# A change to a kernel

A Trainium2 kernel in raw Bass. Each change is traced through the code before it is run; then its result is given, and at the end why.

## The inputs

From the reference program:

~~~python
kernel_name = 'mk_xattn_ffn_d1_seqx_r8_4c5127'
~~~

The reference program's inputs, by name, type and shape:

~~~text
x: float32 [32, 64, 256]
ctx_2048: float32 [32, 64, 256]
L0_xattn_ln_w: float32 [256]
L0_xattn_ln_b: float32 [256]
L0_xattn_wq: float32 [2048, 256]
L0_xattn_wq_scale: float32 []
L0_xattn_q_in_scale: float32 [256]
L0_xattn_wqx: float32 [2048, 256]
L0_xattn_wqx_scale: float32 []
L0_xattn_qx_in_scale: float32 [256]
L0_xattn_wk: float32 [1024, 256]
L0_xattn_wk_scale: float32 []
L0_xattn_k_in_scale: float32 [256]
L0_xattn_wv: float32 [1024, 256]
L0_xattn_wv_scale: float32 []
L0_xattn_v_in_scale: float32 [256]
L0_xattn_w_kv_x: float32 [2048, 256]
L0_xattn_qln_w: float32 [128]
L0_xattn_qln_b: float32 [128]
L0_xattn_kln_w: float32 [128]
L0_xattn_kln_b: float32 [128]
L0_xattn_qxln_w: float32 [128]
L0_xattn_qxln_b: float32 [128]
L0_xattn_kxln_w: float32 [128]
L0_xattn_kxln_b: float32 [128]
L0_xattn_wproj: float32 [256, 4096]
L0_xattn_proj_w_scale: float32 []
L0_xattn_proj_in_scale: float32 []
L0_xattn_proj_smooth: float32 [4096]
L0_ffn_router_w: float32 [256, 8]
L0_ffn_w1: float32 [8, 256, 1024]
L0_ffn_w2: float32 [8, 512, 256]
L0_ffn_w_gate: float32 [256, 1024]
L0_ffn_w_up: float32 [256, 1024]
L0_ffn_w_down: float32 [1024, 256]
~~~

## The kernel

This version passes the check below. Parts that the changes do not touch are left out, as marked.

~~~python
from contextlib import ExitStack
import concourse.bass as bass
from concourse import mybir
F32 = mybir.dt.float32
F16 = mybir.dt.float16
BF16 = mybir.dt.bfloat16
U16 = mybir.dt.uint16
U32 = mybir.dt.uint32
I32 = mybir.dt.int32
ALU = mybir.AluOpType
ACT = mybir.ActivationFunctionType
AX = mybir.AxisListType
RADD = bass.bass_isa.ReduceOp.add
RMAX = bass.bass_isa.ReduceOp.max
P = 128
B, S, H = 32, 64, 256
T = B * S
NT = T // P
KT = H // P
# ... lines 20 to 22 left out
BANK = 512
# ... lines 24 to 26 left out
GU = 4
# ... lines 28 to 35 left out
E, F, SF = 8, 512, 1024
FK = F // P
ET = (2 * T + E * (P - 1)) // P
TURN = 4
CODE = 8
# ... lines 41 to 43 left out
ROW = 2 * H + 4
# ... lines 45 to 52 left out
C_LNW, C_LNB, C_INS, C_HLN, C_SMOOTH, C_WS, C_PROJ = 0, 2, 4, 12, 20, 52, 56
NCOL = 58
JQ, JQX, JK, JV = 0, 1, 2, 3
HLN_Q, HLN_QX, HLN_K, HLN_KX = 0, 1, 2, 3
def build(nc, x, ctxT, cols, w_all, wprojT,
# ... lines 58 to 60 left out
    with ExitStack() as top:
        def sb(name, shape, dt, stack=top, side=None):
            return stack.enter_context(nc.sbuf_tensor(name, shape, dt, side=side))
# ... lines 64 to 72 left out
        ident16 = sb("ident16", [P, P], F16)
        xbuf = nc.dram_tensor("xbuf", [ET * P, ROW // 2], U32, kind="Internal").ap()
        wsum = sb("wsum", [P, NPC], F32)
        rw = sb("rw", [P, KT, E], F32)
        st3 = sb("st3", [P, 6], F32)
        mv3 = sb("mv3", [P, 2], F32)
        ve3 = sb("ve3", [P, 1], F32)
        rs3 = sb("rs3", [P, 1], F32)
        zero = sb("zero", [P, ROW], F16)
        n3 = zero[:, 0:2 * H].bitcast(F32)
        rowbuf = nc.dram_tensor("rowbuf", [P, NT, H], U32, kind="Internal").ap()
        ones = sb("ones", [P, P], F32)
        nst = sb("nst", [P, PIECE], F32)
        rw16 = sb("rw16", [P, KT, 2 * E], F16)
        upow = sb("upow", [P, NJ], F32)
        wjob, whalf, wshift, wroot, ainv, wsc = (sb(n, [P, NJ], F32)
# ... lines 89 to 91 left out
        xhl = sb("xhl", [P, 2, KT, T], F16, dense, "right")
# ... lines 93 to 95 left out
        xq_all = sb("xq", [P, RING, KT, 4, P], F16, attn)
# ... lines 97 to 107 left out
        names = ("share_set aT_done aTh_done aTl_done wst_in1 wst_in0 cscaled w16_in0 "
# ... lines 109 to 113 left out
                 "mx_done sum_done rc_done clip_done pool_var pool_ve pool_pw ve3 rs3 rw_in zero_set xbuf_zero "
                 "iota_done a_done ones_set before_set mv3_done n3_done xT_done t3_done router_done both_done "
                 "rank_done xl_done gap_done egap_done route_step st3_done xn_done xnh_done scattered wl_done "
# ... lines 117 to 123 stand in the diff
                eng.wait_ge(s[name], count)
        def flat(ap):
            return ap.rearrange("p a b -> p (a b)")
        def row(ap, i):
            return flat(ap[:, bass.ds(i, 1), :])
        banks = top.enter_context(ExitStack())
        with ExitStack() as ph:
            cmat = sb("cmat", [P, P], F32, ph)
            xr = sb("xr", [P, 2 * H], F16, ph)
            cmat16 = sb("cmat16", [P, P], F16, ph)
# ... lines 134 to 166 left out
            prob = sb("prob", [P, 2, GU * 2, S], F32, ph)
# ... lines 168 to 177 left out
            b_o = [bank(f"b_o{n}", banks) for n in range(2)]
# ... lines 179 to 247 left out
            def store_rows(sp, t):
                sp.wait_ge(s["xn_done"], t + 1)
                sp.dma_start(rowbuf[:, t, :], xr[:, :].bitcast(U32)).then_inc(s["row_out"], 16)
            def attention_sync(sp):
                sp.dma_start(col[:, :], cols).then_inc(s["cols_in"], 16)
                sp.dma_start(x_sb[:, 0:4, :], x_t[:, 0:4, :]).then_inc(s["x_in0"], 16)
                sp.wait_ge(s["v16_in1"], 16)
                sp.dma_start(cstage, ctxT).then_inc(s["ctx_in"], 16)
                for c in range(1, 4):
                    sp.dma_start(x_sb[:, 4 * c:4 * c + 4, :], x_t[:, 4 * c:4 * c + 4, :]).then_inc(s[f"x_in{c}"], 16)
                for g in (2, 3):
                    for m in (0, 3):
                        n = wide_index(g, m)
                        sp.dma_start(w32[n], group_rows(g, m)).then_inc(s[f"w32_in{n}"], 16)
                sp.dma_start(rw[:, :, :], router.rearrange("(k p) e -> p k e", p=P)).then_inc(s["rw_in"], 16)
                sp.wait_ge(s["zero_set"], 2)
                with sp.Fori(0, ET) as t:
                    sp.dma_start(xbuf[bass.ts(t, P), :], zero[:, :].bitcast(U32)).then_inc(s["xbuf_zero"], 16)
                sp.wait_ge(s["wc_done"], 8 * 4)
                for n in range(NPC):
                    after(sp, "wsq_done", n)
                    sp.dma_start(nst[:, :], ffw[n, :, :]).then_inc(s["nst_in"], 16)
                    if n % 2 and n > 2:
                        store_rows(sp, n // 2 - 1)
            def pe_project(c):
                def step(pe, N):
                    i, r = SLOTS[N]
                    n, kind, u = 4 * N + c, r // 2, r % 2
# ... lines 276 to 279 left out
                    at = (u, 2 + 2 * u, 3 + 2 * u, 6 + u)[c] * BANK
# ... lines 281 to 397 left out
            def act_raw(c):
                def step(act, N):
# ... lines 400 to 402 left out
                    if c < NN:
                        after(act, "norm_done", NN * N + c - 2 * NN + 1)
                        act.activation(raw[:, r % 2, c, :], bk, ACT.Copy).then_inc(s["raw_done"], 1)
                    else:
# ... lines 407 to 409 left out
                        act.activation(dst, bk, ACT.Copy, scale=unit[:, j:j + 1]).then_inc(s["raw_done"], 1)
                return step
            def act_tev(c):
                def step(act, N):
                    r = SLOTS[N][1]
                    kind = r // 2
# ... lines 416 to 419 left out
                    at = C_HLN + 2 * ((HLN_K if c == 0 else HLN_Q) + kind)
                    act.activation(flat(dst), b_tr[:, :], ACT.Identity, scale=col[:, at:at + 1],
                                   bias=col[:, at + 1:at + 2]).then_inc(s["tev_done"], 1)
# ... lines 423 to 428 left out
            def act_weight_squares(act, N):
# ... lines 430 to 432 left out
                act.wait_ge(s["nst_in"], 16 * n + 16)
                act.activation(nst[:, :], nst[:, :], ACT.Square, accum_out=wsum[:, n:n + 1])\
                    .then_inc(s["wsq_done"], 1)
            def act_rows(act, t, part):
                if part == 1:
                    act.wait_ge(s["n3_pool"], t + 1)
                    after(act, "t3_done", t)
                    after(act, "row_out", 16 * t)
                    act.activation(xr[:, 0:H], n3, ACT.Copy, scale=XS).then_inc(s["xnh_done"], 1)
                if part == 2:
                    act.wait_ge(s["t3_done"], t + 1)
                    act.activation(xhl[:, :, :, bass.ts(t, P)], b_t[:, :, :, :], ACT.Copy).then_inc(s["xh_done"], 1)
            def act_ptev(act, N):
# ... lines 446 to 448 left out
                act.activation(flat(probT[:, r % 2, :, :]), b_pt[:, :], ACT.Copy).then_inc(s["ptev_done"], 1)
# ... lines 450 to 481 left out
            def dve_sum(dve, N):
                r = SLOTS[N][1]
                dve.wait_ge(s["exp_done"], N + 1)
                dve.tensor_reduce(sm[:, r % 2, :], prob[:, r % 2, :, :], axis=AX.X, op=ALU.add).then_inc(s["sum_done"], 1)
# ... lines 486 to 545 left out
            def act_token(act, t, part):
# ... lines 547 to 550 left out
                for k in range(KT):
                    act.activation(lnT[:, k, :], b_pt[:, k * P:(k + 1) * P], ACT.Identity,
                                   scale=col[:, C_LNW + k:C_LNW + k + 1], bias=col[:, C_LNB + k:C_LNB + k + 1])\
# ... lines 554 to 562 left out
            def dve_scale_chain(dve, n, at, sums):
                dve.wait_ge(s["wtot_done"], n + 1)
                dve.tensor_scalar(whalf[:, at], sums, 0.5, TINY * TINY, ALU.mult, ALU.max).then_inc(s["wsc_step"], 1)
# ... lines 566 to 572 left out
                dve.tensor_scalar(upow[:, at], wroot[:, at], ROOT_UP, None, ALU.mult).then_inc(s["wsc_step"], 1)
                dve.wait_ge(s["wsc_step"], 5 * n + 4)
                dve.reciprocal(ainv[:, at], upow[:, at]).then_inc(s["wsc_step"], 1)
                dve.wait_ge(s["wsc_step"], 5 * n + 5)
                dve.tensor_scalar(wsc[:, at], ainv[:, at], WTOP, None, ALU.mult).then_inc(s["wsc_done"], 1)
# ... lines 578 to 592 left out
            def pool_rstd(q):
                def step(pool, N):
                    r = SLOTS[N][1]
                    kind = r // 2
# ... lines 597 to 614 left out
                        .then_inc(s["rs_done"], 1)
                return step
            def pool_rows(pool, t, part):
                if part:
                    return
                if isinstance(t, int) and t == 0:
                    pool.wait_ge(s["xbuf_zero"], 16 * ET)
                after(pool, "xn_done", t)
                pool.wait_ge(s["mv3_done"], t + 1)
                pool.tensor_tensor(ve3[:, :], mv3[:, 1:2], epsc[:, 0:1], ALU.add).then_inc(s["ve3"], 1)
                pool.wait_ge(s["ve3"], t + 1)
                pool.tensor_tensor(rs3[:, :], ve3[:, :], neghalf[:, 0:1], ALU.pow).then_inc(s["rs3"], 1)
                pool.wait_ge(s["rs3"], t + 1)
                pool.tensor_scalar(n3, x_sb[:, t, :], mv3[:, 0:1], rs3[:, 0:1], ALU.subtract, ALU.mult).then_inc(s["n3_pool"], 1)
            def attention_tensor(pe, tail):
                def weights(g, *units):
# ... lines 631 to 648 left out
                def shared_sums():
                    pe.wait_ge(s["wjob_done"], 1)
                    pe.wait_ge(s["ptev_done"], SHARED_SLOT + 1)
                    pe.matmul(b_sum[:, 0:3], ones[:, :], wjob[:, 0:3], start=True, stop=True).then_inc(s["wtot_done"], 1)
# ... lines 653 to 694 left out
            def attention_scalar(act, tail):
                def high(g, *units):
                    for n in units:
# ... lines 698 to 703 left out
                        act.activation(w_hi[gi // KB][:, k, bass.ts(gi % KB, BANK)], b_w[u % len(b_w)][:, :], ACT.Copy,
                                       scale=wscale[:, k, bass.ds(gi, 1)]).then_inc(s["whi_done"], 1)
                def squares(n):
# ... lines 707 to 719 left out
                def context_high(n):
                    act.wait_ge(s["wscale_done"], 2)
                    act.activation(ctx_part(ctxh, n), ctx_source(n), ACT.Copy, scale=nsc[:, 1:2]).then_inc(s["ctxh_done"], 1)
# ... lines 723 to 778 left out
            def attention_vector(dve, tail):
# ... lines 780 to 820 left out
                def statistics(c):
# ... lines 822 to 825 left out
                    for t in range(4 * c, 4 * c + 4):
                        dve.wait_ge(s["st_done"], t + 1)
                        dve.bn_aggr(mv[:, t, :], st1[:, t % 4, :]).then_inc(s["mv_done"], 1)
                def low(g, *units):
# ... lines 830 to 863 left out
                def router_weights():
# ... lines 865 to 867 left out
                    dve.scalar_tensor_tensor(rw16[:, :, E:2 * E], rw[:, :, :], nsc[:, 2:3], rw16[:, :, 0:E],
                                             ALU.mult, ALU.subtract).then_inc(s["rw16_done"], 1)
                def shared_scales():
                    dve.wait_ge(s["wsq_done"], 6)
# ... lines 872 to 886 left out
                dve.wait_ge(s["rstd_done"], 1)
# ... lines 888 to 946 left out
            def attention_gpsimd(pool):
# ... lines 948 to 950 left out
                def token_rstd(c):
                    at = slice(4 * c, 4 * c + 4)
                    pool.wait_ge(s["mv_done"], 4 * c + 4)
                    pool.tensor_scalar(var12[:, at], mv[:, at, 1], 1.0 + EPS, EPS * EPS, ALU.mult, ALU.add)\
                        .then_inc(s["ln_step"], 1)
                    pool.wait_ge(s["ln_step"], c + 1)
                    pool.tensor_tensor(rstd12[:, at], var12[:, at], neghalf[:, at], ALU.pow).then_inc(s["rstd_done"], 1)
# ... lines 958 to 969 left out
                pool.affine_select(out=ident[:, :], in_=ident[:, :], compare_op=ALU.not_equal, fill=1.0, base=0,
                                   pattern=[[-1, P]], channel_multiplier=1)
                pool.affine_select(out=cmat[:, :], in_=cmat[:, :], compare_op=ALU.not_equal, fill=1.0 - 1.0 / D, base=0,
                                   pattern=[[-1, P]], channel_multiplier=1).then_inc(s["consts"], 1)
# ... lines 974 to 980 left out
                    load16(1, m)
                for g in (2, 3):
                    for m in (1, 2):
                        pool.wait_ge(s["wc_done"], unit_number(0, 2 * (g - 2) + m - 1, KT - 1) + 1)
                        load16(g, m)
                pool.memset(zero[:, :], 0.0).then_inc(s["zero_set"], 1)
                pool.wait_ge(s["zero_set"], 1)
                pool.iota(zero[:, 2 * H:2 * H + 2].bitcast(I32), pattern=[[0, 1]], base=T, channel_multiplier=1)\
                    .then_inc(s["zero_set"], 1)
                run_slots(pool, [(3, pool_rstd(0)), (3, pool_rstd(1)), (ROWS, pool_rows)],
                          {1: lambda: (token_rstd(1), output_weights(0)), 2: lambda: output_weights(1), 3: lambda: output_weights(2), 4: lambda: (output_weights(3), token_rstd(2), token_rstd(3))}, {})
        attn.close()
        moe = top.enter_context(ExitStack())
        pos = sb("pos", [P, 2, NT], U32, moe)
        ecode = sb("ecode", [P, -(-ET // CODE)], I32, moe)
        esteps = sb("esteps", [P, ecode.shape[1]], I32, moe)
        ehot = sb("ehot", [P, ET, E], F32, moe)
        w1h = sb("w1h", [P, E, KT * 2 * F], F16, moe)
        w1l = sb("w1l", [P, E, KT * 2 * F], F16, moe)
        w2h = sb("w2h", [P, E, FK * H], F16, moe)
        w2l = sb("w2l", [P, E, FK * H], F16, moe)
        ug, uu, uy = (sb(n, [P, ET], F32, moe) for n in ("ug", "uu", "uy"))
        x_rows = xbuf.rearrange("(t p) d -> p t d", p=P)
        with ExitStack() as ph:
            NGT = T // BANK
            NF = SF // P
            NS = NGT * NF
            FIRST = 4 * NT - 2
            JOIN = 4 * NT + 4 - FIRST
# ... lines 1010 to 1012 left out
            place0, place1, place2 = (shared_place(w) for w in (w1l[:, E - 2, :], w2h[:, E - 1, :], w2l[:, E - 1, :]))
# ... lines 1014 to 1030 left out
            base = sb("base", [P, E], F32, ph)
            base2 = sb("base2", [P, E], F32, ph)
            posf = sb("posf", [P, 2, NT], F32, ph)
            eidx = sb("eidx", [P, ET], F32, ph)
            eidx7 = sb("eidx7", [P, ecode.shape[1] * CODE], F32, ph)
            estep = sb("estep", [P, ecode.shape[1] * CODE], F32, ph)
# ... lines 1037 to 1045 left out
            ah = [sb(f"ah{n}", [P, BANK], F16, ph, "right") for n in range(AB)]
            al = [sb(f"al{n}", [P, BANK], F16, ph, "right") for n in range(AB)]
            xn = sb("xn", [P, NT, ROW], F16, ph, "right")
            own = xn[:, :, 2 * H:2 * H + 2].bitcast(I32)
            share = xn[:, :, 2 * H + 2:ROW].bitcast(F32)
            tmp, tmp2 = (w[:, E - 1, 0:2 * ET * E].bitcast(F32).rearrange("p (t e) -> p t e", e=E) for w in (w1h, w1l))
            up1, up1i, up2, uy0 = (w1h[:, E - 2, 2 * n * ET:2 * (n + 1) * ET].bitcast(F32) for n in range(4))
            b_g, b_u, b_y = (b_pj[0], b_tr), (b_pj[1], b_sc), b_o
            gh = [sb(f"gh{n}", [P, KT * P], F16, ph) for n in range(2)]
            gl = [sb(f"gl{n}", [P, KT * P], F16, ph) for n in range(2)]
            uys = sb("uys", [P, ET], F32, ph)
# ... lines 1057 to 1063 stand in the diff
            PIECE_SLOTS = (6, 7, 9, 10) + tuple(range(12, 19)) + (19, 19) + tuple(range(20, 25)) + (25, 25) + tuple(range(26, 30))
            assert len(PIECE_SLOTS) == NPC - 6
            def pieces_at(n):
                return [6 + k for k in range(NPC - 6) if PIECE_SLOTS[k] == n]
            def xrow(t):
                return xn[:, t % NT, :]
# ... lines 1070 to 1075 left out
            def piece(n):
                at = stage[n % 3][:, :], s[f"wst_in{n % 3}"], 16 * (n // 3) + 16
                if n < 4:
                    j, half = n % 2, slice(n // 2 * SF // 2, (n // 2 + 1) * SF // 2)
# ... lines 1080 to 1090 left out
            def act_piece(act, n):
                (src, came, count), j, high, low = piece(n)
                act.wait_ge(came, count)
                act.activation(high, src, ACT.Copy, scale=wsc[:, j:j + 1]).then_inc(s["wh_done"], 1)
# ... lines 1095 to 1100 left out
            def store_group(sp, g):
                sp.wait_ge(s["x2_done"], 2 * g + 2)
                sp.dma_start(out_t[:, 4 * g:4 * g + 4, :], x_sb[:, 4 * g:4 * g + 4, :]).then_inc(s["x_out"], 16)
            @block.sync
            def _(sp):
                attention_sync(sp)
                sp.wait_ge(s["proj_done"], 4 * (4 * NT - 2))
                for n in range(NPC):
                    if n == 2:
                        sp.wait_ge(s["wsq_done"], NPC)
                    after(sp, "wl_done", n - 2)
                    sp.dma_start(stage[n % 3][:, :], ffw[n, :, :]).then_inc(s[f"wst_in{n % 3}"], 16)
                    if n == 4:
                        store_rows(sp, NT - 2)
                    if n == 6:
                        store_rows(sp, NT - 1)
                        sp.wait_ge(s["row_out"], 16 * NT)
                        sp.wait_ge(s["proj_done"], 16 * NT)
                        sp.dma_start(xn[:, :, 0:2 * H].bitcast(U32), rowbuf).then_inc(s["rows_in"], 16)
                    if n in OUT_PIECES:
                        store_group(sp, OUT_PIECES.index(n))
                sp.wait_ge(s["scattered"], 16 * 2 * NT)
                for q in range(-(-ET // TURN)):
                    if q == NT // TURN:
                        store_group(sp, NGT - 1)
                    if q >= NT // TURN:
                        sp.wait_ge(s["y_out"], 16 * (TURN * q - NT + TURN))
                    a, b = TURN * q, min(TURN * q + TURN, ET)
                    sp.dma_start(xn[:, a % NT:a % NT + b - a, :].bitcast(U32), x_rows[:, a:b, :]).then_inc(s[f"xg_in{q % 4}"], 16)
            @block.gpsimd
            def _(pool):
# ... lines 1132 to 1135 left out
                pool.iota(iota_i[:, :], pattern=[[1, ET]], base=0, channel_multiplier=0).then_inc(s["iota_done"], 1)
                pool.affine_select(out=before, in_=ones[:, :], compare_op=ALU.is_gt, fill=0.0, base=0,
                                   pattern=[[1, P]], channel_multiplier=-1).then_inc(s["before_set"], 1)
                pool.wait_ge(s["before_set"], 1)
                pool.wait_ge(s["rows_in"], 16)
                pool.wait_ge(s["pos_done"], 1)
                for slot in range(2):
# ... lines 1143 to 1145 left out
                    for t in range(NT):
                        pool.wait_ge(s["gu_done"], (NT * slot + t) // 2 + 14)
                        pool.indirect_dma_start(xbuf[:, :],
                                                bass.IndirectOffsetOnAxis(ap=pos[:, slot, t:t + 1], axis=0),
                                                xn[:, t, :].bitcast(U32), None).then_inc(s["scattered"], 16)
# ... lines 1151 to 1153 left out
                pool.wait_ge(s["steps_set"], 1)
# ... lines 1155 to 1162 left out
                for t in range(ET):
                    if t % TURN == 0:
# ... lines 1165 to 1167 left out
                        pool.wait_ge(s["ysb_done"], t + 1)
                    else:
                        apart = landed(t)
                        pool.wait_ge(s["ysb_done"], t + 1)
                        pool.wait_ge(s["y_out"], apart)
                    pool.indirect_dma_start(out[:, :], bass.IndirectOffsetOnAxis(ap=xrow(t)[:, 2 * H:2 * H + 2].bitcast(I32), axis=0),
                                            xrow(t)[:, 0:2 * H].bitcast(F32), None, compute_op=ALU.add).then_inc(s["y_out"], 16)
                pool.wait_ge(s["y_out"], 16 * ET)
            @block.tensor
            def _(pe):
                def gather_T(t):
                    if t % TURN == 0:
                        pe.wait_ge(s[f"xg_in{t // TURN % 4}"], 16 * (t // NT + 1))
                    after(pe, "gl_done", t)
                    for k in range(2 * KT):
                        last = pe.transpose(b_x[:, k * P:(k + 1) * P], xrow(t)[:, k * P:(k + 1) * P], ident16[:, :])
                    last.then_inc(s["gT_done"], 1)
                def first(t, e):
                    n = t % 2
                    pe.wait_ge(s["gl_done"], t + 1)
                    if t < 2:
                        pe.wait_ge(s["a_done"], NS - 1 + t)
                    after(pe, "ea_done", t - 1)
                    for k in range(KT):
                        for m, (xx, w) in enumerate(((gh, w1h), (gh, w1l), (gl, w1h))):
                            for c, o in enumerate((b_g[n], b_u[n])):
                                at = k * 2 * F + c * F
                                last = pe.matmul(o[:, :], xx[n][:, k * P:(k + 1) * P],
# ... lines 1196 to 1201 stand in the diff
                    after(pe, "aTl_done", t)
                    for m, a in enumerate((ah, al)):
                        for c in range(FK):
                            last = pe.transpose(b_a[:, m, c * P:(c + 1) * P], a[n][:, c * P:(c + 1) * P], ident16[:, :])
                    last.then_inc(s["aT_done"], 1)
                def second(t, e):
                    n = t % 2
# ... lines 1209 to 1218 stand in the diff
                codes = []
                def load_codes():
                    pe.wait_ge(s["codes_set"], 1)
                    held = [pe.alloc_register(f"code{n}") for n in range(ecode.shape[1])]
                    pe.reg_load(held, ecode[0:1, :])
                    codes.extend(bass.RuntimeValue.of_register_unchecked(reg, min_val=0, max_val=E ** CODE - 1) for reg in held)
                def expert(t):
                    reg = pe.alloc_register(f"expert{t}")
                    pe.reg_mov(reg, codes[t // CODE] // E ** (t % CODE) % E)
                    return bass.RuntimeValue.of_register_unchecked(reg, min_val=0, max_val=E - 1)
                def gather(t):
                    return lambda: gather_T(t)
                es = []
# ... lines 1232 to 1245 left out
                def up_part(c, g, f):
                    n = NF * g + f
                    w, b = ((sw[0], b_g), (sw[1], b_u))[c]
                    for k in range(KT):
                        for m, (part, xx) in enumerate(((0, xh), (0, xl), (1, xh))):
                            last = pe.matmul(b[f % 2][:, :], w[part][:, k * SF + f * P:k * SF + (f + 1) * P],
                                             xx[:, k, g * BANK:(g + 1) * BANK],
                                             start=(k == 0 and m == 0), stop=(k == KT - 1 and m == 2))
                    if c:
                        last.then_inc(s["gu_done"], 1)
                def up(pe, g, f):
# ... lines 1257 to 1264 stand in the diff
                        if n == 0:
                            pe.wait_ge(s["xh_done"], 4)
                            pe.wait_ge(s["raw_done"], 16 * NT)
# ... lines 1268 to 1280 stand in the diff
                    n = NF * g + f
                    pe.wait_ge(s["al_done"], n + 1)
# ... lines 1283 to 1289 left out
                    for t in range(4):
                        for m, (a, part) in enumerate(((ah, 0), (ah, 1), (al, 0))):
# ... lines 1292 to 1301 left out
                def expert_sums():
                    pe.wait_ge(s["wjob_done"], 2)
                    pe.wait_ge(s["x1_done"], NT)
                    pe.matmul(b_wt, ones[:, :], wjob[:, 3:NJ], start=True, stop=True).then_inc(s["wtot_done"], 1)
# ... lines 1306 to 1308 left out
                tail = {}
                for n in range(JOIN + 1):
                    tail[FIRST - 1 + n, "project 0"] = first_gate(n)
                    tail[FIRST - 1 + n, "project 1"] = first_up(n)
                tail[FIRST + 3, "project 3"] = downs(0)
                tail[FIRST + 4, "first transposes"] = expert_sums
                tail[FIRST + 4, "project 3"] = downs(1, 2)
                tail[FIRST + 5, "project 3"] = downs(3, 4)
                attention_tensor(pe, tail)
                run_slots3(pe, [(1, up, "up"), (-1, down, "down")], {
# ... lines 1319 to 1333 stand in the diff
                    n = t % 2
                    act.wait_ge(s["gT_done"], t + 1)
                    after(act, "eh_done", t - 1)
# ... lines 1337 to 1343 stand in the diff
                    n = t % 2
                    act.wait_ge(s["ea_done"], t + 1)
                    after(act, "aT_done", t - 1)
                    act.activation(ah[n][:, :], a32[n][:, :], ACT.Copy).then_inc(s["eah_done"], 1)
                def high_T(t):
                    n = t % 2
                    act.wait_ge(s["aT_done"], t + 1)
                    after(act, "ey_done", t - 1)
# ... lines 1352 to 1358 stand in the diff
                    high_x(1)
                    gate_x(0)
                    split(0)
                    high_x(2)
                    gate_x(1)
                    split(1)
                    high_T(0)
                def gap_exp():
                    act.wait_ge(s["gap_done"], 1)
                    act.activation(egap[:, :], gap[:, :], ACT.Exp, scale=us[:, 4:5]).then_inc(s["egap_done"], 1)
                def gate(act, g, f):
# ... lines 1370 to 1372 left out
                    act.activation(sg[f % 2][:, :], b_g[f % 2][:, :], ACT.Silu, scale=us[:, 0:1]).then_inc(s["sg_done"], 1)
                def weights(act, g, f):
                    for n in pieces_at(NF * g + f):
                        act_piece(act, n)
                def high(act, g, f):
                    n = NF * g + f
                    act.wait_ge(s["a_done"], n + 1)
                    after(act, "ys_done", n - AB + 1)
                    act.activation(ah[f % AB][:, :], a32[f % 2][:, :], ACT.Copy).then_inc(s["ah_done"], 1)
# ... lines 1382 to 1389 left out
                tail = {(FIRST - 3, "tokens"): shared(0), (FIRST - 2, "raw 1"): shared(1), (FIRST - 1, "raw 3"): units_known}
                for n in range(JOIN):
                    tail[FIRST + n, "first eviction" if n else "raw 1"] = lambda n=n: gate(act, 0, n)
                    tail[FIRST + n, "rows"] = lambda n=n: high(act, 0, n)
                for n in range(2, 6):
                    tail[FIRST - 2 + n, "tokens"] = shared(n)
# ... lines 1396 to 1413 stand in the diff
                def link(ins):
                    steps[0] += 1
                    ins.then_inc(s["route_step"], 1)
                    dve.wait_ge(s["route_step"], steps[0])
                def expert_scales():
                    dve.wait_ge(s["wsq_done"], NPC)
# ... lines 1420 to 1425 left out
                def choose():
# ... lines 1427 to 1430 left out
                    link(dve.tensor_tensor(logits, b_lg[:, :, 0:E], logits, ALU.add))
                    for t in range(NT):
# ... lines 1433 to 1440 stand in the diff
                    dve.tensor_copy(idxf[:, :, :], idx8[:, :, 0:2]).then_inc(s["route_step"], 1)
                    steps[0] += 1
                    dve.wait_ge(s["iota_done"], 1)
                    link(dve.tensor_copy(iota_f[:, :], iota_i[:, :]))
# ... lines 1445 to 1447 left out
                    link(last)
                    dve.tensor_tensor(both, hot[0], hot[1], ALU.add).then_inc(s["both_done"], 1)
                def scores():
                    dve.wait_ge(s["egap_done"], 1)
                    link(dve.tensor_scalar(den[:, :], egap[:, :], 1.0, None, ALU.add))
# ... lines 1453 to 1463 left out
                def expert_scans():
# ... lines 1465 to 1473 left out
                def rows():
# ... lines 1475 to 1484 left out
                def tiles():
# ... lines 1486 to 1491 left out
                def codes():
                    def digit(n):
                        return eidx7[:, n:ecode.shape[1] * CODE:CODE]
                    link(dve.tensor_copy(codef[CODE - 1][:, :], digit(CODE - 1)))
                    for n in range(CODE - 2, -1, -1):
                        link(dve.scalar_tensor_tensor(codef[n][:, :], codef[n + 1][:, :], float(E), digit(n),
                                                      ALU.mult, ALU.add))
                    dve.tensor_copy(ecode[:, :], codef[0][:, :]).then_inc(s["codes_set"], 1)
                    link(dve.tensor_tensor(ehot[:, :, :], iota_f[:, 0:E].unsqueeze(1).to_broadcast([P, ET, E]),
                                           eidx7[:, 0:ET].unsqueeze(2).to_broadcast([P, ET, E]), ALU.is_equal))
                def landings():
                    def digit(n):
# ... lines 1504 to 1512 stand in the diff
                                                      ALU.mult, ALU.add))
                    dve.tensor_copy(esteps[:, :], stepf[0][:, :]).then_inc(s["steps_set"], 1)
                def expert_units():
# ... lines 1516 to 1521 left out
                def expert_units_end():
# ... lines 1523 to 1530 left out
                def low(dve, g, f):
# ... lines 1532 to 1535 left out
                def product(dve, g, f):
                    n = NF * g + f
                    dve.wait_ge(s["sg_done"], n + 1)
                    after(dve, "al_done", n - 1)
                    dve.scalar_tensor_tensor(a32[f % 2][:, :], b_u[f % 2][:, :], us[:, 1:2], sg[f % 2][:, :],
                                             ALU.mult, ALU.mult).then_inc(s["a_done"], 1)
# ... lines 1542 to 1544 left out
                def low_x(t):
                    n = t % 2
                    dve.wait_ge(s["gh_done"], t + 1)
                    dve.tensor_copy(gl[n][:, :], b_x[:, H:2 * H]).then_inc(s["gl_done"], 1)
                    dve.tensor_tensor(uys[:, t:t + 1], uy[:, t:t + 1],
                                      xrow(t)[:, 2 * H + 2:ROW].bitcast(F32), ALU.mult)
# ... lines 1551 to 1556 stand in the diff
                def split(t):
                    n = t % 2
                    dve.wait_ge(s["eah_done"], t + 1)
                    dve.scalar_tensor_tensor(al[n][:, :], a32[n][:, :], 1.0, ah[n][:, :], ALU.mult, ALU.subtract)\
                        .then_inc(s["eal_done"], 1)
                def low_T(t):
                    n = t % 2
                    dve.wait_ge(s["aTh_done"], t + 1)
                    dve.tensor_copy(aTl[n][:, :], b_a[:, 1, :]).then_inc(s["aTl_done"], 1)
# ... lines 1566 to 1584 left out
                def counts_and_scans():
                    counts()
                    tile_scans()
                tail = {(FIRST - 2, "token norm"): shared(0), (FIRST - 2, "squares 2"): shared(1),
                        (FIRST + 2, "tokens"): expert_scales}
# ... lines 1590 to 1618 stand in the diff
    from concourse.bass_utils import run_bass_kernel_spmd as run
    def tr(a):
        return np.ascontiguousarray(np.asarray(a).T)
    def columns(name):
        return np.asarray(inputs[name]).reshape(-1, P).T
# ... lines 1624 to 1648 left out
    dense = [half for pair in zip(halves(w_gate), halves(w_up)) for half in pair]
    experts = [part for e in range(E) for part in (pieces(w1[e]), pieces(w2[e]))]
    arrays["router_w"] = np.ascontiguousarray(inputs["L0_ffn_router_w"])
    arrays["ffw"] = np.ascontiguousarray(np.concatenate([np.stack(dense), pieces(w_down)] + experts))
    nc = bacc.Bacc("TRN2", target_bir_lowering=False, num_devices=1)
    args = [nc.dram_tensor(f"in_{n}", v.shape, mybir.dt.from_np(v.dtype), kind="ExternalInput").ap()
            for n, v in arrays.items()]
    out = nc.dram_tensor("out_0", (T + P, H), F32, kind="ExternalOutput").ap()
    build(nc, *args, out)
    r = run(nc, [{f"in_{n}": v for n, v in arrays.items()}], core_ids=[0])
    return np.ascontiguousarray(r.results[0]["out_0"][:T]).reshape(B, S, H)
~~~

## The check

Each version is built for the chip and then run in the instruction-level simulator with its race detector on. The run must end, and the outputs must be finite and agree with the reference within bounds. A version can fail by a data race, a semaphore race, a deadlock, NaN or inf, wrong values, a read of memory that it has not written, or a refusal by the build. The simulator fills memory that was never written with NaN and refuses most reads of bytes that still belong to an earlier tile.

## Change 1, to the kernel above

~~~diff
--- before.py
+++ after.py
@@ -117,7 +117,7 @@
                  "wsc_step wsc_done wh_done al_done x2_done us_done sg_done ah_done ys_done "
                  "gu_done ysb_done gT_done y_out gl_done ea_done eh_done eal_done ey_done gh_done esg_done "
                  "eah_done units_done unit_step x_out counts_read ctx_2048 pos_done wjob_done "
-                 "wsq_done wtot_done nst_in wst_in2 x ln_step mv_done rstd_done x_in0 x_in1 x_in2 x_in3 n3_pool rw16_done row_out rows_in codes_set steps_set xg_in0 xg_in1 xg_in2 xg_in3").split()
+                 "wsq_done wtot_done nst_in wst_in2 x ln_step mv_done rstd_done x_in0 x_in1 x_in2 x_in3 n3_pool rw16_done row_out rows_in codes_set steps_set eg_done xg_in0 xg_in1 xg_in2 xg_in3").split()
         s = {n: sem(n) for n in names}
         def after(eng, name, count):
             if not (isinstance(count, int) and count <= 0):
@@ -1057,7 +1057,7 @@
             aTh, aTl = ah[2:4], al[2:4]
             b_a = b_pt[:, :].bitcast(F16).rearrange("p (m c) -> p m c", m=2)
             b_x = b_acc[:, :].bitcast(F16)[:, 0:2 * H]
-            b_ey = b_o[0][:, 0:H]
+            b_ey = [b[:, 0:H] for b in b_o]
             b_rank, b_tot = (b_acc[:, n * P:(n + 1) * P] for n in range(2))
             b_wt = b_acc[:, 0:NJ - 3]
             block = ph.enter_context(nc.Block())
@@ -1196,6 +1196,18 @@
                                                  w[:, bass.ds(e, 1), at:at + F].rearrange("p a b -> p (a b)"),
                                                  start=(k == 0 and m == 0), stop=(k == KT - 1 and m == 2))
                     last.then_inc(s["eh_done"], 1)
+                def first_end(t, e):
+                    n = t % 2
+                    pe.wait_ge(s["gl_done"], t + 1)
+                    after(pe, "ea_done", t - 1)
+                    for c, (o, name) in enumerate(((b_g[n], "eg_done"), (b_u[n], "eh_done"))):
+                        for k in range(KT):
+                            for m, (xx, w) in enumerate(((gh, w1h), (gh, w1l), (gl, w1h))):
+                                at = k * 2 * F + c * F
+                                last = pe.matmul(o[:, :], xx[n][:, k * P:(k + 1) * P],
+                                                 w[:, bass.ds(e, 1), at:at + F].rearrange("p a b -> p (a b)"),
+                                                 start=(k == 0 and m == 0), stop=(k == KT - 1 and m == 2))
+                        last.then_inc(s[name], 1)
                 def product_T(t):
                     n = t % 2
                     pe.wait_ge(s["eal_done"], t + 1)
@@ -1209,10 +1221,10 @@
                     pe.wait_ge(s["aTl_done"], t + 1)
                     if t == 0:
                         pe.wait_ge(s["x2_done"], 2 * NGT)
-                    after(pe, "ysb_done", t)
+                    after(pe, "ysb_done", t - 1)
                     for c in range(FK):
                         for m, (a, w) in enumerate(((aTh, w2h), (aTh, w2l), (aTl, w2h))):
-                            last = pe.matmul(b_ey, a[n][:, c * P:(c + 1) * P],
+                            last = pe.matmul(b_ey[n], a[n][:, c * P:(c + 1) * P],
                                              w[:, bass.ds(e, 1), c * H:(c + 1) * H].rearrange("p a b -> p (a b)"),
                                              start=(c == 0 and m == 0), stop=(c == FK - 1 and m == 2))
                     last.then_inc(s["ey_done"], 1)
@@ -1257,8 +1269,9 @@
                     n = NF * g + f
                     if f == 0:
                         pe.wait_ge(s["xh_done"], 4 * g + 4)
+                    after(pe, "sg_done", n - 1)
+                    up_part(0, g, f)
                     after(pe, "a_done", n - 1)
-                    up_part(0, g, f)
                     up_part(1, g, f)
                 def first_gate(n):
                     def run():
@@ -1268,13 +1281,14 @@
                         if n == 1:
                             pe.wait_ge(s["tev_done"], NN * 4 * NT)
                         pe.wait_ge(s["wl_done"], 2 if n < 4 else 4)
-                        after(pe, "a_done", n - 1)
+                        after(pe, "sg_done", n - 1)
                         up_part(0, 0, n)
                     return run
                 def first_up(n):
                     def run():
                         if n == 1:
                             pe.wait_ge(s["sub_done"], 4 * NT)
+                        after(pe, "a_done", n - 1)
                         up_part(1, 0, n)
                     return run
                 def down(pe, g, f):
@@ -1319,15 +1333,18 @@
                     (6, "up"): last_routes, (10, "up"): ranks, (20, "up"): load_codes,
                     (31, "up"): gather(0), (31, "down"): begin, (32, "down"): begin_end,
                 })
-                for t in range(ET):
-                    if t + 2 < ET:
-                        first(t + 2, es[t + 2])
-                    if t + 3 < ET:
-                        gather_T(t + 3)
-                        es.append(expert(t + 3))
+                for t in range(ET - 3):
+                    first(t + 2, es[t + 2])
+                    gather_T(t + 3)
+                    es.append(expert(t + 3))
                     second(t, es[t])
-                    if t + 1 < ET:
-                        product_T(t + 1)
+                    product_T(t + 1)
+                first_end(ET - 1, es[ET - 1])
+                product_T(ET - 2)
+                second(ET - 3, es[ET - 3])
+                product_T(ET - 1)
+                second(ET - 2, es[ET - 2])
+                second(ET - 1, es[ET - 1])
             @block.scalar
             def _(act):
                 def high_x(t):
@@ -1337,7 +1354,10 @@
                     act.activation(gh[n][:, :], b_x[:, 0:H], ACT.Copy).then_inc(s["gh_done"], 1)
                 def gate_x(t):
                     n = t % 2
-                    act.wait_ge(s["eh_done"], t + 1)
+                    if t < ET - 1:
+                        act.wait_ge(s["eh_done"], t + 1)
+                    else:
+                        act.wait_ge(s["eg_done"], 1)
                     act.activation(sg[n][:, :], b_g[n][:, :], ACT.Silu, scale=ug[:, t:t + 1])\
                         .then_inc(s["esg_done"], 1)
                 def split(t):
@@ -1352,7 +1372,7 @@
                     act.activation(aTh[n][:, :], b_a[:, 0, :], ACT.Copy).then_inc(s["aTh_done"], 1)
                 def output(t):
                     act.wait_ge(s["ey_done"], t + 1)
-                    act.activation(xrow(t)[:, 0:2 * H].bitcast(F32), b_ey, ACT.Copy, scale=uys[:, t:t + 1])\
+                    act.activation(xrow(t)[:, 0:2 * H].bitcast(F32), b_ey[t % 2], ACT.Copy, scale=uys[:, t:t + 1])\
                         .then_inc(s["ysb_done"], 1)
                 def begin():
                     act.wait_ge(s["units_done"], 1)
@@ -1396,18 +1416,21 @@
                 attention_scalar(act, tail)
                 act.wait_ge(s["wsc_done"], 2)
                 run_slots3(act, [(0, gate, "gate"), (0, weights, "weights"), (0, high, "high")],
-                           {(8, "high"): gap_exp, (31, "gate"): lambda: high_x(0)})
+                           {(8, "gate"): gap_exp, (31, "gate"): lambda: high_x(0)})
                 begin()
-                for t in range(ET):
-                    if t + 2 < ET:
-                        gate_x(t + 2)
-                    if t + 3 < ET:
-                        high_x(t + 3)
-                    if t + 2 < ET:
-                        split(t + 2)
+                for t in range(ET - 3):
+                    gate_x(t + 2)
+                    high_x(t + 3)
+                    split(t + 2)
                     output(t)
-                    if t + 1 < ET:
-                        high_T(t + 1)
+                    high_T(t + 1)
+                gate_x(ET - 1)
+                high_T(ET - 2)
+                split(ET - 1)
+                output(ET - 3)
+                high_T(ET - 1)
+                output(ET - 2)
+                output(ET - 1)
             @block.vector
             def _(dve):
                 steps = [0]
@@ -1433,8 +1456,8 @@
                         last = dve.max(top8[:, t, :], logits[:, t, :])
                     link(last)
                     dve.tensor_tensor(gap[:, :], top8[:, :, 1], top8[:, :, 0], ALU.subtract).then_inc(s["gap_done"], 1)
-                def indices():
-                    for t in range(NT):
+                def indices(half):
+                    for t in range(NT // 2 * half, NT // 2 * (half + 1)):
                         last = dve.max_index(idx8[:, t, :], top8[:, t, :], logits[:, t, :])
                     link(last)
                 def marks():
@@ -1504,9 +1527,7 @@
                         return estep[:, n:ecode.shape[1] * CODE:CODE]
                     dve.memset(estep[:, 0:1], 0.0)
                     dve.memset(estep[:, ET:ecode.shape[1] * CODE], 0.0)
-                    link(dve.tensor_tensor(estep[:, 1:ET], eidx[:, 1:ET], eidx[:, 0:ET - 1], ALU.is_gt))
-                    link(dve.scalar_tensor_tensor(estep[:, 1:ET], eidx[:, 1:ET], float(E), estep[:, 1:ET],
-                                                  ALU.is_ge, ALU.max))
+                    link(dve.tensor_tensor(estep[:, 1:ET], eidx7[:, 1:ET], eidx7[:, 0:ET - 1], ALU.is_gt))
                     link(dve.tensor_copy(stepf[CODE - 1][:, :], digit(CODE - 1)))
                     for n in range(CODE - 2, -1, -1):
                         link(dve.scalar_tensor_tensor(stepf[n][:, :], stepf[n + 1][:, :], float(E), digit(n),
@@ -1551,6 +1572,8 @@
                 def product_x(t):
                     n = t % 2
                     dve.wait_ge(s["esg_done"], t + 1)
+                    if t == ET - 1:
+                        dve.wait_ge(s["eh_done"], ET)
                     after(dve, "eal_done", t - 1)
                     dve.scalar_tensor_tensor(a32[n][:, :], b_u[n][:, :], uu[:, t:t + 1], sg[n][:, :],
                                              ALU.mult, ALU.mult).then_inc(s["ea_done"], 1)
@@ -1590,29 +1613,30 @@
                 for n in range(JOIN):
                     if n:
                         tail[FIRST + n, "token norm"] = lambda n=n: low(dve, 0, n - 1)
-                    tail[FIRST + n, "norm 0"] = lambda n=n: product(dve, 0, n)
+                    tail[FIRST + n, ("prob", "squares 1", "squares 1", "norm 0", "norm 0", "norm 0")[n]] = lambda n=n: product(dve, 0, n)
                 for n in range(2, 6):
                     tail[FIRST - 2 + n, "rows"] = shared(n)
                 tail[FIRST + 4, "squares 1"] = expert_scales_end
                 attention_vector(dve, tail)
                 run_slots3(dve, [(-2, outputs, "outputs"), (-1, low, "low"), (0, product, "product"),
                                  (0, weights_low, "weights")], {
-                    (7, "weights"): choose, (8, "weights"): indices, (9, "weights"): marks,
-                    (10, "weights"): scores, (11, "weights"): counts_and_scans,
-                    (12, "weights"): expert_scans, (13, "weights"): rows, (14, "weights"): tiles,
-                    (15, "weights"): codes, (16, "weights"): expert_units, (17, "weights"): expert_units_end, (18, "weights"): landings,
+                    (7, "product"): choose, (8, "low"): lambda: indices(0), (9, "low"): lambda: indices(1),
+                    (9, "product"): marks, (11, "low"): scores, (12, "low"): counts_and_scans,
+                    (13, "low"): expert_scans, (14, "low"): rows, (15, "low"): tiles,
+                    (16, "low"): codes, (18, "low"): expert_units, (19, "low"): landings,
+                    (20, "low"): expert_units_end,
                     (31, "product"): first_low, (32, "low"): begin,
                 })
                 begin_end()
-                for t in range(ET):
-                    if t + 2 < ET:
-                        product_x(t + 2)
-                    if t + 3 < ET:
-                        low_x(t + 3)
-                    if t + 2 < ET:
-                        split(t + 2)
-                    if t + 1 < ET:
-                        low_T(t + 1)
+                for t in range(ET - 3):
+                    product_x(t + 2)
+                    low_x(t + 3)
+                    split(t + 2)
+                    low_T(t + 1)
+                product_x(ET - 1)
+                low_T(ET - 2)
+                split(ET - 1)
+                low_T(ET - 1)
 def kernel(**inputs):
     import numpy as np
     import concourse.bacc as bacc
~~~

### Trace

1. Diff in order.
- Semaphore `eg_done` is added.
- `b_ey` becomes two views, one per `b_o` bank.
- `first_end` is new: gate matmuls bump `eg_done`, up matmuls bump `eh_done`.
- `second` waits `ysb_done` at t-1 instead of t and writes `b_ey[n]`.
- `up`, `first_gate` and `first_up`: the gate half waits `sg_done`, the up half waits `a_done`.
- The last three PE tiles are reordered.
- `gate_x` waits `eg_done` on the last tile, and `output` reads `b_ey[t % 2]`.
- `gap_exp` moves to (8,"gate"), and the ACT ending is reordered.
- `indices` is split in halves.
- `landings` compares `eidx7` and loses the `is_ge` term.
- `product_x` gains an `eh_done` wait.
- DVE tail keys and routing positions move, and the DVE ending is reordered.

2. Constants. T=2048, NT=16, ET=(4096+1016)//128=39, NGT=4, NF=8, NS=32, FIRST=62, JOIN=6. The pieces number 6+8*3=30, so NPC-6=24, which matches the 24 entries in `PIECE_SLOTS`.

3. Does `eg_done` exist before use? It is in `names`, and `s` is built from that list. One increment occurs, in `first_end`, and the only wait is `eg_done` at 1. The total number of semaphores lies in omitted lines; one more is a small growth.

4. Output banks. `second(t)` writes `b_o[t%2]`. Its last reader is `output(t-2)`, and `ysb_done` >= t-1 means outputs 0..t-2 are done. For t=2 the count is 1, so output(0) is done; for t=20 it is 19; for t=38 it is 37, so output(36) is done. Earlier dense use of `b_o[1]`: `second(0)` waits `x2_done` at 8, the full count of all four groups, and `second(1)` follows on PE. ACT reading one bank while PE writes the other is not a collision under the Trainium skill's "PSUM — Partial Sum Buffer" page, which bases collisions on bank × quadrant.

5. Dense pipeline. `b_g[f%2]` at unit n was last read by `gate(n-2)`; `sg_done` >= n-1 covers it (n=10: gates 0..8). `b_u` and `sg` were last read by `product(n-2)`; `a_done` >= n-1 now precedes the up half. Can `gate(n)` overwrite `sg` early? `gu_done` comes from the up half, issued after `a_done`, so the gate's data dependence on unit n carries that order; its wait line itself is omitted. `first(0)` and `first(1)` still wait `a_done` 31 and 32, covering both bank pairs.

6. PE ending. The loop covers t=0..35: first up to 37, gather up to 38, second up to 35, product_T up to 36. `es` has index 38 by then. Next: first_end(38), product_T(37), second(36), product_T(38), second(37), second(38). Each tile appears once. `eh_done` reaches 39.

7. Banks in `first_end(38)`. It waits `gl_done` 39 and `ea_done` 37, so product_x(36), hence gate_x(36), finished with pair 0. `gate_x(38)` waits `eg_done` 1 and reads `b_g[0]` while PE fills `b_u[0]`: `b_pj[0]` and `b_pj[1]`, separate entries whose allocation is omitted. `product_x(38)` waits `esg_done` 39 and `eh_done` 39, so both halves are finished. `sg[0]` was freed by product_x(36), through the same PE wait.

8. Is there a cycle at the end? product_T(37) needs `eal_done` 38 and `aTl_done` 37, both from loop trip 35. ACT high_T(37) needs `aT_done` 38 and `ey_done` 36 (second(35)). second(36) needs `aTl_done` 37. product_T(38) needs `eal_done` 39 and `aTl_done` 38. DVE runs product_x(38), low_T(37), split(38); ACT runs gate_x(38), high_T(37), split(38). DVE low_T(37) needs only ACT high_T(37), already issued behind gate_x(38). ACT high_T(38) needs `ey_done` 37, and second(36) precedes product_T(38) on PE. No cycle. `ah[0]` is rewritten after `aT_done` 37; `aTh[1]` after second(35), `aTh[0]` after second(36). All are protected.

9. Routing moves. DVE order within a step is outputs, low, product, weights. Hence choose (7), indices 0 (8), indices 1 (9 low), marks (9 product), scores (11), counts (12), scans (13), rows (14), tiles (15), codes (16), units (18), landings (19), units end (20). Dependencies keep their order, and `link` counts in the same trace order. `indices` covers 0..7 and 8..15. PE ranks at (10,"up") needs `both_done` from step 9; load_codes at 20 needs step 16. gap_exp on ACT step 8 needs choose on DVE step 7, which needs product(7) and PE step 6. No cycle.

10. Scratch life: `tmp` lies in `w1h[E-1]`, `tmp2` in `w1l[E-1]`, `up1` and its relatives in `w1h[E-2]`. Expert 6 pieces are k=18..20, slots 25, 25, 26; expert 7 slots 27..29. The last routing use is step 20, so no piece overwrites live scratch.

11. Tail products. product(n) needs low(n-2), placed in the previous slot, and gate(n) in ACT slot 62+n, which needs PE slot 61+n. Keys (63,"squares 1") and (64,"squares 1") do not clash with (66,"squares 1"). Label "prob" and the order inside a DVE slot are omitted, so whether product(0) precedes DVE work that ACT needs first cannot be read.

12. Landings. Formerly tiles with `eidx >= E` always stepped, so each filler tile waited for earlier landings. Now, reading `eidx7` as the clamped index that `codes` takes as an octal digit, filler tiles continue expert 7 without a step. Do they share rows? `zero` places index T+p, so each unused tile adds to rows 2048..2175, possibly alongside expert 7's partial tile. The Trainium skill's "DMA: Bandwidth & Descriptors" page says overlapping accumulates may lose updates. The added rows are zero inputs with zero share, and the result keeps only `out_0[:T]`, so values stay right. Real rows are unique inside one expert, and every true expert change (6 to 7 too) still steps.

13. Whether the detector flags those dump-row accumulates depends on how it treats indirect offsets on one queue, and `landed` is omitted. Same-expert accumulates into `out` already run without a step, and so do the scatters into `xbuf`, but they touch distinct rows. This stays a possible race, not a shown one.

14. Weighing. The pipeline waits close with exact counts, and no deadlock shows in the printed ending. The riskiest access is the unstepped accumulate of filler tiles into the dump rows; its value effect is closed by `["out_0"][:T]`, its ordering is not. The second risk is label "prob". A pass is the likelier forecast, with a data race as the leading alternative.

Verdict before the run: it passes the check (chance of passing: 66 in 100).

### Result

The version failed with a data race.

~~~text
RaceCondition: Single-core race (core 0)
READ(out_0) without proper synchronization with prior op WRITE(out_0) that updates y_out to 592, but this READ only waited on y_out >= 576. Both are SDMA packets (numbered per (queue, engine) ring, over the whole run, in the order their producers registered them): prior is packet #84 on SWDGE queue 0 (qPoolDynamic) engine 0; current is packet #85 on SWDGE queue 0 (qPoolDynamic) engine 0: same ring (engine 0), but no packet from #84 up to (not including) #85 carries DMB, and a bit on the later packet itself orders nothing before it. Remedy: DMB on the earlier packet (or one between them) if the [cut]
Prior Instruction I-2122 :  PL DMACopy out=[dt.float32@out_0_set:[[256, 2176], [1, 256]]] in=[dt.float32@xn_set+1032:[[4128, 128], [1, 256]], dt.int32@xn_set+1288:[[4128, 128], [1, 1]], R[Pool_last_index_2120]] queue=qPoolDynamic mode=Copy oob_is_err=True cce_op=AluOpType.add single_packet=False ant_dge_precooked=False  update:S[y_out]+=16
Current Instruction I-2135 :  PL DMACopy out=[dt.float32@out_0_set:[[256, 2176], [1, 256]]] in=[dt.float32@xn_set+1290:[[4128, 128], [1, 256]], dt.int32@xn_set+1546:[[4128, 128], [1, 1]], R[Pool_last_index_2133]] queue=qPoolDynamic mode=Copy oob_is_err=True cce_op=AluOpType.add single_packet=False ant_dge_precooked=False  update:S[y_out]+=16
~~~

## Trying a fix

Step 13 left this race possible. Row offsets 1032 and 1290 are 4 and 5 times 258, so the accumulates are tiles 36 and 37: tile 36 brings `y_out` to 592, tile 37 waited for 576. Filler tiles need their landing steps back; the message's remedy is cut.

~~~diff
--- before.py
+++ after.py
@@ -1529,4 +1529,6 @@
                     dve.memset(estep[:, ET:ecode.shape[1] * CODE], 0.0)
                     link(dve.tensor_tensor(estep[:, 1:ET], eidx7[:, 1:ET], eidx7[:, 0:ET - 1], ALU.is_gt))
+                    link(dve.scalar_tensor_tensor(estep[:, 1:ET], eidx[:, 1:ET], float(E), estep[:, 1:ET],
+                                                  ALU.is_ge, ALU.max))
                     link(dve.tensor_copy(stepf[CODE - 1][:, :], digit(CODE - 1)))
                     for n in range(CODE - 2, -1, -1):
~~~

`eidx` keeps index 8 for filler tiles, so `is_ge` marks each one, the first after expert 7 included, while `eidx7` still marks true expert changes. Tile 37 should then wait for 592. The added `link` counts itself on `route_step`, and `eidx` has its own buffer. A fault after tile 37, hidden by the stop, is the remaining risk, and it looks small. Chance of passing: 90 in 100.

The patched version passed the check.

The run confirms that restoring the `is_ge` term cures the fault for the check; the patched version was not run on a chip. It brings back the instruction that change 1 dropped and orders the filler accumulates again, so that part of the change is taken back; `eidx7` and the reorderings stay. "Filler tiles need their landing steps back" is too strong: separate dump rows would also do. The forecast's index 8 and wait for 592 guess at omitted lines, `landed` among them.

## Why change 1 failed

Within one ring, a read after an earlier packet's write is not ordered, and nothing is ordered across engines. The Trainium skill's "DMA: Bandwidth & Descriptors" page asks for the earlier accumulate's semaphore. The patch differs by the `is_ge` term alone and passes, so this term supplied that wait; the lines that turn `esteps` into the wait are left out. By the code the result on a chip likely stays unharmed: only zeros are added there and `["out_0"][:T]` drops those rows (not run).

On a chip. Only the checker objects to this; by the code and the pages no harm to the result on a chip follows (not run).

The trace in hindsight. Step 12 reached the cause.

Step 13 stopped short: "This stays a possible race, not a shown one." It left open that the detector might excuse indirect accumulates on one queue. Its comparison with same-expert accumulates and the `xbuf` scatters does not help, since by its own words those touch distinct rows.

Step 14 then forecast a pass although the ordering was, in its words, not closed. The value effect, closed by `["out_0"][:T]`, does not help there: the check fails a data race whatever the bytes are worth.

The printed code was enough to suspect this strongly. `base=T, channel_multiplier=1` gives one block to all pads, the removed `is_ge` line was the filler term, and `pool.wait_ge(s["y_out"], apart)`, beside the `esteps` that `landings` packs, suggests that the waits come from the steps, though `landed` is omitted.

The patched version leaves the PE, ACT and DVE reorderings and step 11's "prob" placement as the change made them, and it passes the check with them.

To carry over. When a change drops a term that decides which accumulating scatters wait, list the destination rows of padding tiles as well as real ones; to pass this check, scatters that share a dump row need a completion wait between them, or separate rows, even if the contents are discarded.
